# A change to a kernel

A Trainium2 kernel in raw Bass. Each change is traced through the code before it is run; then its result is given, and at the end why.

## The inputs

The reference program's inputs, by name, type and shape:

~~~text
L0_attn_x: float32 [16, 512, 128]
L0_attn_qkv_w: float32 [384, 128]
L0_attn_qkv_b: float32 [384]
L0_attn_proj_w: float32 [128, 128]
L0_attn_proj_b: float32 [128]
L0_ffn_router_w: float32 [160, 128]
L0_ffn_expert_bias: float32 [160]
L0_ffn_w_gate: float32 [160, 64, 128]
L0_ffn_w_down: float32 [160, 128, 64]
L0_ffn_w_gate_shared: float32 [64, 128]
L0_ffn_w_down_shared: float32 [128, 64]
L0_c: float32 [16, 128]
L0_wmod: float32 [128, 768]
~~~

## The kernel

This version passes the check below. Parts that the changes do not touch are left out, as marked.

~~~python
from contextlib import ExitStack
import concourse.bass as bass
import concourse.mybir as mybir
from concourse.alu_op_type import AluOpType as ALU
F32, BF16, I32, U32 = mybir.dt.float32, mybir.dt.bfloat16, mybir.dt.int32, mybir.dt.uint32
ACT = mybir.ActivationFunctionType
AX = mybir.AxisListType
P = 128
NB, S, D = 16, 512, 128
NT = S // P
H, HD = 16, 8
NE, TOPK, INTER = 160, 8, 64
NPAGE = NE + NB * S * TOPK // P
GRP = 4
NGRP = NPAGE // GRP
PCOL = -(-NPAGE // P)
SLOTS = 8
MAXROW = 48
Q_RUNS = ((0, (0, 0, 0)), (3, (1, 1)), (5, (2,)))
K_RUNS = ((0, (0, 1, 2)), (3, (0, 1)), (5, (0,)))
EPS = 1e-5
# ... lines 22 to 32 stand in the diff
    def done(self, ins, name):
        assert self.names[self.k % len(self.names)] == name, (name, self.names[self.k % len(self.names)])
        self.k += 1
        ins.then_inc(self.sem, 1)
    def wait(self, eng, name, n):
        wait(eng, self.sem, n * len(self.names) + self.names.index(name) + 1)
def wait(eng, sem, value):
    if not isinstance(value, int) or value > 0:
        eng.wait_ge(sem, value)
    if not isinstance(value, int) and eng.engine == mybir.EngineType.SP:
        apart(eng)
def apart(eng):
    eng.nop(nofuse=True)
def merge(*streams):
    timed = []
    for order, (steps, start, end, *lag) in enumerate(streams):
        share = (end - start) / len(steps)
        for k, step in enumerate(steps):
            for j, (name, f) in enumerate(step.items()):
                at = start + share * (k + 0.5 + j * (lag[0] if lag else 0.9) / max(len(step) - 1, 1))
                timed.append((at, order, k, j, {name: f}))
    return [t[-1] for t in sorted(timed, key=lambda t: t[:4])]
def run(eng_name, eng, steps):
    for step in steps:
        if eng_name in step:
            step[eng_name](eng)
def build(nc, x, wts, bvec, brow, wexp, wds, const, constb, out):
    with ExitStack() as ctx:
        def sb(name, shape, dt=F32):
            return ctx.enter_context(nc.sbuf_tensor(name, shape, dt))
        def sem(name):
# ... lines 64 to 71 stand in the diff
        w_all = sb("w_all", [P, nw])
        col = {}
        at = 0
# ... lines 75 to 82 left out
        wds_sb = sb("wds_sb", [INTER, D])
        c_all = sb("c_all", [P, const.shape[1]])
        cosT, sinT = c_all[:, 0:S], c_all[:, S:2 * S]
# ... lines 86 to 93 stand in the diff
        masked = sb("masked", [P, 2, S], BF16)
        ones_row = sb("ones_row", [1, P])
# ... lines 96 to 101 left out
        mod = sb("mod", [P, 6, NB])
# ... lines 103 to 107 left out
        vh = sb("vh", [P, NB, S])
        qm = sb("qm", [P, 2, 2, S], BF16)
        km = sb("km", [P, 2, 2, S], BF16)
        qe = sb("qe", [P, 2, 2, S], BF16)
        ke = sb("ke", [P, 2, 2, S], BF16)
# ... lines 113 to 116 left out
        var = sb("var", [P, NT])
        rstd = sb("rstd", [P, NT])
        xn = sb("xn", [P, NT, D])
        hT = sb("hT", [P, S])
        rot_a = sb("rot_a", [P, S])
        rot_b = sb("rot_b", [P, S])
        full = sb("full", [P, S])
        rest = sb("rest", [P, S])
# ... lines 125 to 129 left out
        oT = sb("oT", [P, 2, S])
# ... lines 131 to 133 left out
        onT, att = on_att[:, 0, :], on_att[:, 1, :]
        stat2 = sb("stat2", [P, NT, 6])
        mv2 = sb("mv2", [P, NT, 2])
        var2 = sb("var2", [P, NT])
# ... lines 138 to 155 stand in the diff
            .rearrange("p (k e) -> p k e", k=TOPK)
        page_bc = sb("page_bc", [P, 2, NE])
# ... lines 158 to 168 left out
        bank = [ctx.enter_context(nc.psum_tensor(f"bank{i}", [P, 512], F32)) for i in range(8)]
        MX, ST, PV, MA, MB = bank[0:2], bank[2:5], bank[5], bank[6], bank[7]
        s_const, s_x, s_zero, s_set, s_zfill, s_rest = (
            sem(n) for n in ("s_const", "s_x", "s_zero", "s_set", "s_zfill", "s_rest"))
        s_modd, s_modp, s_moda = sem("s_modd"), sem("s_modp"), sem("s_moda")
        pre_d = Events(sem("pre_d"), ["stats", "aggr", "var", "xn", "q_a", "q_b", "q", "k_a", "k_b", "k", "v"])
        pre_g = Events(sem("pre_g"), ["rstd", "q_rest", "q_3", "k_rest", "k_3"])
        pre_a = Events(sem("pre_a"), ["hT", "q_1", "q_2", "k_1", "k_2"])
        pre_p = Events(sem("pre_p"), ["T", "q_a", "q_b", "k_a", "k_b", "v"])
        s_store = {"q": sem("s_store_q"), "k": sem("s_store_k")}
        s_mxp, s_mxd = sem("s_mxp"), sem("s_mxd")
        fin_d = Events(sem("fin_d"), ["m1", "rest", "m2", "m3"])
        s_finp, s_fina, s_mstore = sem("s_finp"), sem("s_fina"), sem("s_mstore")
        s_ldm = [sem(f"s_ldm{c}") for c in range(4)]
        s_lde = [sem(f"s_lde{c}") for c in range(4)]
        s_exp, s_exa = sem("s_exp"), sem("s_exa")
# ... lines 185 to 201 stand in the diff
                            src[:, :].rearrange("p (o t) -> p o t", o=1).broadcast_to([P, 2, S])).then_inc(s_rest, 16)
        setup = [
            {"sp": lambda e: [
                e.dma_start(xr[:, 0:NT, :], x[0].rearrange("(t p) d -> p t d", p=P)).then_inc(s_x, 16),
                e.dma_start(w_all[:, :], wts).then_inc(s_const, 16),
                e.dma_start(c_all[:, :], const).then_inc(s_const, 16),
                e.dma_start(cb_all[:, :], constb).then_inc(s_const, 16),
                e.dma_start(bv_bc[:, :], bvec.partition_broadcast(P)).then_inc(s_const, 16),
# ... lines 210 to 215 left out
            {"pool": lambda e: [
# ... lines 217 to 219 left out
             "dve": lambda e: [
                e.memset(zerob[:, :], 0.0).then_inc(s_set, 1),
                e.memset(oneb[:, :], 1.0).then_inc(s_set, 1),
                e.memset(mhalf[:, :], -0.5).then_inc(s_set, 1),
                e.memset(ones_row[:, :], 1.0).then_inc(s_set, 1),
                e.memset(zero_row[:, :], 0.0).then_inc(s_set, 1),
                e.memset(fill[:, :], 0.0).then_inc(s_set, 1),
# ... lines 227 to 237 stand in the diff
                               e.tensor_scalar(sig_c[:, :], sig_c[:, :], 1.0, None, ALU.add).then_inc(s_modd, 1),
                               e.wait_ge(s_modd, 1),
                               e.reciprocal(sig_c[:, :], sig_c[:, :]).then_inc(s_modd, 1),
                               e.wait_ge(s_modd, 2),
                               e.tensor_tensor(silu_c[:, :], sig_c[:, :], col["cT"], ALU.mult).then_inc(s_modd, 1)]},
# ... lines 243 to 261 left out
        def xtile(n, t):
            return xr[:, bass.ds(n * NT + t, 1), :].rearrange("p o d -> p (o d)")
        def seq(n):
            return xr[:, bass.ds(n * NT, NT), :]
# ... lines 266 to 271 left out
        ZG = 4
        Z0 = (NE // GRP + S * TOPK // P // GRP) // ZG
# ... lines 274 to 280 stand in the diff
        def clears(n):
            return [{"sp": lambda e, z=z: clear(e, n * ZN + (Z0 - ZN + z))} for z in range(ZN)]
        def pre(n):
            steps = []
            def ln(e):
                if isinstance(n, int):
                    e.wait_ge(s_x, (16, 32, 48, 80)[n])
                pre_d.wait(e, "v", n - 1)
# ... lines 289 to 298 left out
                pre_d.done(e.tensor_scalar(var[:, :], mv[:, :, 1], EPS, None, ALU.add), "var")
# ... lines 300 to 525 left out
        def pair(*units):
            def pe(e):
                for begin, product, _, _ in units:
                    begin(e)
                    product(e, 0)
                for k in range(1, 4):
                    for _, product, n, _ in units:
                        if k < n:
                            product(e, k)
            return pe
# ... lines 536 to 557 left out
                def take(e):
                    e.wait_ge(s_pv, 4 * n + c + 1)
                    wait(e, s_ot, 4 * n + c - 1)
                    e.activation(oT[:, c % 2, :], PV[:, :], ACT.Identity).then_inc(s_ov, 1)
# ... lines 562 to 582 left out
        def core(ne, nm):
# ... lines 584 to 599 left out
            while todo_m or todo_e:
# ... lines 601 to 608 left out
                step = {"pe": pair(*units_m, *units_e)}
# ... lines 610 to 617 left out
                    steps.append(max_end(nm))
                    steps.extend(exp_loads(nm, (0,)))
# ... lines 620 to 626 stand in the diff
            e.indirect_dma_start(
                out=pages, in_=h2[:, t, :], in_offset=None,
                out_offset=bass.IndirectOffsetOnAxis(ap=pos_s[:, t * TOPK + k:t * TOPK + k + 1], axis=0),
            ).then_inc(s_scat, 16)
        def post(n):
            steps = []
            P_, A_, D_, G_ = post_p, post_a, post_d, post_g
# ... lines 634 to 647 left out
            def gate(e):
                P_.wait(e, "proj", n)
                A_.done(e.activation(att, MB[:, :], ACT.Identity, bias=ga_bp[:, bass.ds(n, 1)],
                                     scale=mcol(2, n)), "att")
# ... lines 652 to 659 left out
                D_.done(e.tensor_tensor(seq(n), seq(n), MB[:, :].rearrange("p (t d) -> p t d", d=D), ALU.add), "x1")
# ... lines 661 to 672 left out
                D_.done(e.tensor_scalar(var2[:, :], mv2[:, :, 1], EPS, None, ALU.add), "var")
# ... lines 674 to 712 left out
            def top(e):
                A_.wait(e, "log1", n)
                apart(e)
# ... lines 716 to 728 stand in the diff
            def choose(e):
                D_.wait(e, "cut", n)
                P_.wait(e, "z1", n - 1)
                D_.done(e.tensor_scalar(chosen[:, :, :], logit_cut[:, :, :], NEG, None, ALU.is_equal), "chosen")
            def count(e):
                D_.wait(e, "chosen", n)
# ... lines 735 to 741 stand in the diff
                A_.done(e.activation(sg[:, :, :], v8[:, :, :], ACT.Exp, scale=-1.0), "sig")
            def weigh(e):
                A_.wait(e, "sig", n)
# ... lines 745 to 833 left out
            def back(e):
                D_.wait(e, "zs1", n)
                for t in range(NT):
                    last = e.transpose(MB[:, t * P:(t + 1) * P], h2T[:, t * P:(t + 1) * P], ident)
                P_.done(last, "h2")
# ... lines 839 to 858 stand in the diff
            return [{"pool": lambda e, t=t, k=k: scatter(e, n, t, k)} for t in range(NT) for k in range(TOPK)]
        def turn_a(i, ex_=True, pre_=True, mx_=True, post_=True, scat_=True):
# ... lines 861 to 880 left out
                streams.append((scatters(i - 2), 0.0, 0.8))
# ... lines 882 to 907 stand in the diff
                e.wait_ge(s_ends, 16 * NB),
                wait(e, s_pv, 4 * NB),
# ... lines 910 to 916 stand in the diff
                                 page_no[:, c:c + 1], 0.0, ALU.is_le, ALU.add,
                                 accum_out=small[:, 1, c:c + 1]) for c in range(PCOL)][-1].then_inc(s_tabd, 1),
                e.wait_ge(s_tabd, 1),
                e.scalar_tensor_tensor(out=small[:, 2, :], in0=small[:, 1, :], scalar=-float(NE), in1=small[:, 0, :],
                                       op0=ALU.mult, op1=ALU.add).then_inc(s_tabd, 1),
                e.tensor_scalar(small[:, 3, :], page_no, float(NE), None, ALU.is_lt).then_inc(s_tabd, 1),
                e.wait_ge(s_tabd, 3),
# ... lines 924 to 927 left out
                e.tensor_tensor(small[:, 0, :], small[:, 0, :], small[:, 2, :], ALU.add).then_inc(s_tabd, 1),
                e.wait_ge(s_tabd, 6),
                e.tensor_scalar(table_i[:, :], small[:, 0, :], float(P), float((NE - 1) * P), ALU.mult, ALU.min)
                 .then_inc(s_tabd, 1)]},
            {"sp": lambda e: [
                e.wait_ge(s_tabd, 7),
                e.dma_start(table_d.rearrange("(c p) -> p c", p=P), table_i[:, :],
# ... lines 935 to 1022 stand in the diff
                        last = e.matmul(GT[g % 2][half:half + 64, (j // 2) * P:(j // 2 + 1) * P],
                                        w_in[:, g, j, 0:INTER], x_T[g % 2][:, j * P:(j + 1) * P],
                                        start=True, stop=True)
                    last.then_inc(s_G, 1)
                def silu(e, G=G - 1, g=(g - 1) % 4):
                    e.wait_ge(s_G, G + 1)
                    wait(e, s_Y, G - 1)
                    e.activation(h_g[g % 2], GT[g % 2][:, 0:2 * P], ACT.Silu).then_inc(s_H, 1)
                def down(e, G=G - 2, g=(g - 2) % 4):
                    e.wait_ge(s_H, G + 1)
                    wait(e, s_YD, G - 1)
                    wait(e, s_YA, G - 1)
                    for j in range(GRP):
                        half = 64 * (j % 2)
                        last = e.matmul(YP[g % 2][j % 2][:, (j // 2) * D:(j // 2 + 1) * D],
                                        h_g[g % 2][half:half + 64, (j // 2) * P:(j // 2 + 1) * P],
                                        w_in[half:half + 64, g, j, INTER:WROW], start=True, stop=True)
# ... lines 1040 to 1054 stand in the diff
                if not (first and g < 2):
                    pe.append(down)
                    dve.append(lambda e, f=y_out: f(e, 0, s_YD))
                    act.append(lambda e, f=y_out: f(e, 1, s_YA))
                if not (first and g < 1) and not (end and g > 0):
                    pe.append(gate)
# ... lines 1061 to 1169 stand in the diff
                run(name, e, turn_a(-2, ex_=False, mx_=False, post_=False, scat_=False))
                run(name, e, turn_a(-1, ex_=False, post_=False, scat_=False))
                run(name, e, turn_a(0, post_=False, scat_=False))
                run(name, e, turn_a(1, scat_=False))
                with e.Fori(2, NB - 2) as i:
                    run(name, e, turn_a(i))
                run(name, e, turn_a(NB - 2, pre_=False))
                run(name, e, turn_a(NB - 1, pre_=False, mx_=False))
# ... lines 1178 to 1204 stand in the diff
        block.gpsimd(program("pool"))
        block.tensor(program("pe"))
        block.vector(program("dve"))
        block.scalar(program("act"))
def kernel(L0_attn_x, L0_attn_qkv_w, L0_attn_qkv_b, L0_attn_proj_w, L0_attn_proj_b, L0_ffn_router_w,
# ... lines 1210 to 1217 left out
    h2, par, d = np.arange(8), np.arange(2), np.arange(HD)
# ... lines 1219 to 1222 left out
    wts = np.concatenate([
# ... lines 1224 to 1227 left out
    wexp = np.concatenate([wg, np.concatenate([wd, wd], axis=1)], axis=2).reshape(NE * P, WROW)
    freqs = (1.0 / 10000.0 ** (np.arange(HD // 2, dtype=np.float32) / np.float32(HD // 2))).astype(np.float32)
    angle = np.arange(S, dtype=np.float32)[:, None] * freqs[None, :]
    dd = order % HD
# ... lines 1232 to 1241 stand in the diff
    constb = np.concatenate([np.eye(P), (r < c) + TAKEN * (r == c), np.ones((P, P)), pick_lo, np.roll(pick_lo, P // 2, axis=1), np.tile(late, (2, 1)),
                             np.zeros((P, S - P)),
# ... lines 1244 to 1253 left out
~~~

## The check

Each version is built for the chip and then run in the instruction-level simulator with its race detector on. The run must end, and the outputs must be finite and agree with the reference within bounds. A version can fail by a data race, a semaphore race, a deadlock, NaN or inf, wrong values, a read of memory that it has not written, or a refusal by the build. The simulator fills memory that was never written with NaN and refuses most reads of bytes that still belong to an earlier tile.

## Change 1, to the kernel above

~~~diff
--- before.py
+++ after.py
@@ -22,11 +22,11 @@
 SCALE = 1.0 / HD ** 0.5
 NEG = -3.0e38
 WROW = INTER + D
-BASE, IDS, WTS = D, D + 1, D + 1 + TOPK
-ROW = WTS + TOPK
 TAKEN = float(2 ** 18)
-TAKERS = NB * S * TOPK
-FREE = 4 * GRP * P
+TILES = 8
+BPT = 7
+BODIES = 4
+LONE = NGRP // 4 - BPT * BODIES
 class Events:
     def __init__(self, sem, names):
         self.sem, self.names, self.k = sem, names, 0
@@ -64,8 +64,8 @@
             return ctx.enter_context(nc.semaphore(name))
         qd = nc.dram_tensor("q_stacks", (NB, 2, 64, 8 * S), BF16, kind="Internal").ap()
         kd = nc.dram_tensor("k_stacks", (NB, 2, 64, 8 * S), BF16, kind="Internal").ap()
-        pages = nc.dram_tensor("pages", (NPAGE * P, ROW), F32, kind="Internal").ap()
-        results = nc.dram_tensor("results", (TAKERS + FREE, D), F32, kind="Internal").ap()
+        pages = nc.dram_tensor("pages", (NPAGE * P, D), F32, kind="Internal").ap()
+        results = nc.dram_tensor("results", (NPAGE * P, D), F32, kind="Internal").ap()
         ends_d = nc.dram_tensor("page_ends", (1, NB * NE), F32, kind="Internal").ap()
         table_d = nc.dram_tensor("page_table", (PCOL * P,), I32, kind="Internal").ap()
         nw = wts.shape[1]
@@ -86,8 +86,6 @@
         ident = c_all[:, 2 * S:2 * S + P]
         iota_e = c_all[:, 2 * S + P:2 * S + P + NE]
         page_no = c_all[:, 2 * S + P + NE:2 * S + P + NE + PCOL]
-        o_ = 2 * S + P + NE + PCOL
-        row_0, row_free = c_all[:, o_:o_ + NT], c_all[:, o_ + NT:o_ + NT + GRP]
         cb_all = sb("cb_all", [P, 10 * P], BF16)
         identb, upper, onesb, pick_lo, pick_hi, late = (cb_all[:, i * P:(i + 1) * P] for i in range(6))
         mask_w = cb_all[:, 6 * P:10 * P]
@@ -138,18 +136,18 @@
         rstd2 = sb("rstd2", [P, NT])
         xn2 = sb("xn2", [P, NT, D])
         h2T = sb("h2T", [P, S])
-        h2 = sb("h2", [P, NT, ROW])
+        h2 = sb("h2", [P, NT, D])
         logit = sb("logit", [P, NT, NE])
-        free_rows = sb("free_rows", [P, GRP, ROW])
+        free_rows = sb("free_rows", [P, GRP, D])
         logit_cut = on_att[:, :, :].rearrange("p a t -> p (a t)")[:, 0:NT * NE].rearrange("p (t k) -> p t k", k=NE)
         chosen = sb("chosen", [P, NT, NE], BF16)
         v8 = sb("v8", [P, NT, TOPK])
-        i8 = sb("i8", [P, NT, TOPK], U32)
         pos8 = sb("pos8", [P, NT, TOPK])
-        row_of = sb("row_of", [P, NT])
         sg = sb("sg", [P, NT, TOPK])
         sg_sum = sb("sg_sum", [P, NT])
         pos_s = sb("pos_s", [P, NT * TOPK], U32)
+        pos_all = sb("pos_all", [P, NB, NT * TOPK], U32)
+        wts_all = sb("wts_all", [P, NB, NT * TOPK])
         step_p = sb("step_p", [P, 2, NE])
         place = xn2[:, :, :].rearrange("p t d -> p (t d)")[:, 0:2 * NE].rearrange("p (t k) -> p t k", k=NE)
         junk = on_att[:, :, :].rearrange("p a t -> p (a t)").bitcast(BF16)[:, 0:TOPK * NE] \
@@ -185,17 +183,16 @@
         s_pv, s_ov, s_ot, s_rd, s_on, s_vx = (sem(n) for n in ("s_pv", "s_ov", "s_ot", "s_rd", "s_on", "s_vx"))
         post_p = Events(sem("post_p"), ["onT", "proj", "attT", "h2T", "log0", "log1", "cnt", "bc", "z0", "z1", "h2"])
         post_a = Events(sem("post_a"), ["onT", "att", "h2T", "h2T_keep", "log0", "log1", "sig", "bc", "h2"])
-        post_d = Events(sem("post_d"), ["x1", "stats", "aggr", "var", "xn", "v8", "i8", "cut", "chosen",
+        post_d = Events(sem("post_d"), ["x1", "stats", "aggr", "var", "xn", "v8", "cut", "chosen",
                                         "w1", "w2", "w3", "w4", "w5", "total", "total_i", "full_i", "newp", "endp",
                                         "curd0", "jump0", "jump", "openrow", "filled", "fill", "curd1", "curd2", "cur", "nextp",
                                         "step0", "zs0", "place0", "pos0", "step1", "zs1", "place1", "pos1",
-                                        "pos_s", "base", "ids", "wts", "row_of"])
+                                        "pos_s", "pos_all", "wts"])
         post_g = Events(sem("post_g"), ["rstd"])
         s_scat = sem("s_scat")
         s_ends = sem("s_ends")
         s_tab, s_tabd, s_tabp = sem("s_tab"), sem("s_tabd"), sem("s_tabp")
-        s_out = sem("s_out")
-        SETDONE = 13
+        SETDONE = 9
         def plain_rows(e, n):
             for d, src in ((qd, zerob), (kd, oneb)):
                 e.dma_start(d[bass.ds(n, 1), :, MAXROW:64].rearrange("o a r (g t) -> (r g) (o a) t", t=S),
@@ -227,11 +224,7 @@
                 e.memset(nextp[:, :], float(NE)).then_inc(s_set, 1),
                 e.wait_ge(s_const, 96),
                 e.tensor_copy(cur[:, :], iota_e[0:1, :]).then_inc(s_set, 1),
-                e.tensor_copy(row_of[:, :], row_0).then_inc(s_set, 1),
-                e.memset(free_rows[:, :, 0:BASE], 0.0).then_inc(s_set, 1),
-                e.memset(free_rows[:, :, IDS:WTS], -1.0).then_inc(s_set, 1),
-                e.memset(free_rows[:, :, WTS:ROW], 0.0).then_inc(s_set, 1),
-                e.tensor_copy(free_rows[:, :, BASE], row_free).then_inc(s_set, 1)]},
+                e.memset(free_rows[:, :, :], 0.0).then_inc(s_set, 1)]},
             {"act": lambda e: [e.wait_ge(s_const, 96),
                                e.activation(sig_c[:, :], col["cT"], ACT.Exp, scale=-1.0).then_inc(s_moda, 1)]},
             {"dve": lambda e: [e.wait_ge(s_moda, 1),
@@ -274,7 +267,7 @@
         ZN = S * TOPK // P // GRP // ZG
         def clear(e, z):
             dst = pages[bass.ds(z * (ZG * GRP * P), ZG * GRP * P), :].rearrange("(b p r) c -> p b (r c)", b=ZG, p=P)
-            src = free_rows[:, :, :].rearrange("p (o r) c -> p o (r c)", o=1).broadcast_to([P, ZG, GRP * ROW])
+            src = free_rows[:, :, :].rearrange("p (o r) c -> p o (r c)", o=1).broadcast_to([P, ZG, GRP * D])
             e.dma_start(dst, src).then_inc(s_zfill, 16)
         def first_clears():
             return [{"sp": lambda e, z=z: [e.wait_ge(s_set, SETDONE), clear(e, z)]} for z in range(Z0)]
@@ -620,7 +613,7 @@
             return steps + todo + (exp_loads(nm, (1,)) if nm is not None else [])
         def scatter(e, n, t, k):
             if t == 0 and k == 0:
-                post_d.wait(e, "wts", n)
+                post_d.wait(e, "pos_s", n)
                 post_a.wait(e, "h2", n)
                 wait(e, s_zfill, 16 * (Z0 + ZN * n))
                 apart(e)
@@ -716,13 +709,9 @@
                 for t in range(NT):
                     last = e.max(v8[:, t, :], logit[:, t, :])
                 D_.done(last, "v8")
-            def top_at(e):
+            def cut(e):
                 D_.wait(e, "v8", n)
                 apart(e)
-                for t in range(NT):
-                    last = e.max_index(i8[:, t, :], v8[:, t, :], logit[:, t, :])
-                D_.done(last, "i8")
-            def cut(e):
                 for t in range(NT):
                     last = e.match_replace(logit_cut[:, t, :], v8[:, t, :], logit[:, t, :], NEG)
                 D_.done(last, "cut")
@@ -735,7 +724,7 @@
                 for t in range(NT):
                     last = e.matmul(MB[0:1, 0:NE], onesb[:, 0:1], chosen[:, t, :], start=(t == 0), stop=(t == NT - 1))
                 P_.done(last, "cnt")
-            steps += [{"dve": top}, {"dve": top_at}, {"dve": cut}, {"dve": choose, "pe": count}]
+            steps += [{"dve": top}, {"dve": cut}, {"dve": choose, "pe": count}]
             def sig(e):
                 D_.wait(e, "v8", n)
                 D_.wait(e, "wts", n - 1)
@@ -839,20 +828,18 @@
             def back_keep(e):
                 P_.wait(e, "h2", n)
                 wait(e, s_scat, 16 * NT * TOPK * n)
-                A_.done(e.activation(h2[:, :, 0:D], MB[:, :].rearrange("p (t d) -> p t d", d=D), ACT.Identity), "h2")
+                A_.done(e.activation(h2[:, :, :], MB[:, :].rearrange("p (t d) -> p t d", d=D), ACT.Identity), "h2")
             steps.append({"pe": back, "act": back_keep})
             def keep(e):
                 D_.wait(e, "pos1", n)
                 wait(e, s_scat, 16 * NT * TOPK * n)
                 D_.done(e.tensor_scalar(pos_s[:, :], pos8[:, :, :].rearrange("p t k -> p (t k)"), -TAKEN, None, ALU.add), "pos_s")
-                D_.done(e.tensor_copy(h2[:, :, BASE], row_of[:, :]), "base")
-                D_.done(e.tensor_scalar(h2[:, :, IDS:WTS], i8[:, :, :], float(P), None, ALU.mult), "ids")
+                D_.done(e.tensor_scalar(pos_all[:, bass.ds(n, 1), :].rearrange("p o k -> p (o k)"),
+                                        pos8[:, :, :].rearrange("p t k -> p (t k)"), -TAKEN, None, ALU.add), "pos_all")
                 D_.done(e.scalar_tensor_tensor(
-                    out=h2[:, :, WTS:ROW], in0=sg[:, :, :], scalar=2.5,
+                    out=wts_all[:, bass.ds(n, 1), :].rearrange("p o (t k) -> p (o t) k", k=TOPK), in0=sg[:, :, :], scalar=2.5,
                     in1=sg_sum[:, :].rearrange("p (t o) -> p t o", o=1).broadcast_to([P, NT, TOPK]),
                     op0=ALU.mult, op1=ALU.mult), "wts")
-                D_.wait(e, "base", n)
-                D_.done(e.tensor_scalar(row_of[:, :], row_of[:, :], float(S * TOPK), None, ALU.add), "row_of")
             steps.append({"dve": keep})
             return steps
         def scatters(n):
@@ -882,26 +869,24 @@
             return merge(*streams)
         small = sb("small", [P, 4, PCOL])
         tab = qm[0:1, :, :, :].rearrange("p a h t -> p (a h t)").bitcast(I32)[:, 0:PCOL * P]
-        page_expert = km[:, :, :, :].rearrange("p a h t -> p (a h t)").bitcast(F32)[:, 0:NPAGE]
         table_i = sb("table_i", [P, PCOL], I32)
         arena = prob[:, :, :].rearrange("p a b -> p (a b)")
         ends_bc = arena[:, 0:NB * NE]
         ends_junk = arena[:, NB * NE:4 * NB * NE].bitcast(BF16).rearrange("p (c e) -> p c e", c=PCOL)
         w_in = arena[:, 0:4 * GRP * WROW].rearrange("p (g j w) -> p g j w", g=4, j=GRP)
-        o_ = 2 * NB * NE
+        o_ = 4 * GRP * WROW
+        x_in = arena[:, o_:o_ + 4 * GRP * D].rearrange("p (g j c) -> p g j c", g=4, j=GRP)
+        o_ += 4 * GRP * D
         x_T = [arena[:, o_ + i * 512:o_ + (i + 1) * 512] for i in range(2)]
         h_g = [arena[:, o_ + 1024 + i * 256:o_ + 1024 + (i + 1) * 256] for i in range(2)]
-        x_in = arena[:, o_ + 1536:o_ + 1536 + 4 * GRP * ROW].rearrange("p (g j c) -> p g j c", g=4, j=GRP)
+        gb_bc = arena[:, 8192:8192 + NB * D].rearrange("p (n d) -> p n d", d=D)
         y_sb = v_ext[:, :, :, :].rearrange("p t h d -> p (t h d)").rearrange("p (g j d) -> p g j d", g=4, j=GRP)
-        hit, hit_k, hit_w = (sb(n, [P, GRP, TOPK]) for n in ("hit", "hit_k", "hit_w"))
-        rank_of = sb("rank_of", [P, GRP])
-        free_set = sb("free_set", [P, GRP])
-        w_of = sb("w_of", [P, 4, GRP])
-        res_row = sb("res_row", [P, 4, GRP], U32)
+        y8 = vh[:, :, :].rearrange("p n t -> p (n t)").rearrange("p (i k d) -> p i k d", i=TILES, k=TOPK)
+        o_sb = oT[:, :, :].rearrange("p a t -> p (a t)").rearrange("p (i d) -> p i d", d=D)
+        s_wl = [sem(f"s_wl{g}") for g in range(4)]
         s_xl = [sem(f"s_xl{g}") for g in range(4)]
         s_ys = [sem(f"s_ys{g}") for g in range(4)]
         s_T, s_XT, s_G, s_H, s_Y, s_YD, s_YA = (sem(n) for n in ("s_T", "s_XT", "s_G", "s_H", "s_Y", "s_YD", "s_YA"))
-        own_d = Events(sem("own_d"), ["hit", "hit_k", "hit_w", "rank", "set", "w", "place", "row"])
         LAST = NB - 1
         table = [
             {"sp": lambda e: [
@@ -910,7 +895,7 @@
                 e.dma_start(ends_bc, ends_d[0, :].partition_broadcast(P)).then_inc(s_tab, 16)]},
             {"dve": lambda e: [
                 e.wait_ge(s_tab, 16),
-                post_d.wait(e, "row_of", LAST),
+                post_d.wait(e, "wts", LAST),
                 [e.tensor_scalar(ends_junk[:, c, :], ends_bc, page_no[:, c:c + 1], 0.0, ALU.is_le, ALU.add,
                                  accum_out=small[:, 0, c:c + 1]) for c in range(PCOL)],
                 [e.tensor_scalar(junk[:, c, 0:NB], ends_bc.rearrange("p (n k) -> p n k", k=NE)[:, :, NE - 1],
@@ -935,88 +920,123 @@
                             allow_slow_non_contiguous=True).then_inc(s_tab, 16),
                 e.wait_ge(s_tab, 32),
                 e.dma_start(tab[:, :], table_d.rearrange("(o c) -> o c", o=1)).then_inc(s_tab, 16),
-                e.dma_start(page_expert.bitcast(I32), table_d[0:NPAGE].partition_broadcast(P)).then_inc(s_tab, 16),
-                e.wait_ge(s_tab, 64),
-                e.wait_ge(s_scat, 16 * NT * TOPK * NB)]},
-            {"dve": lambda e: [
-                e.wait_ge(s_tab, 64),
-                e.tensor_copy(page_expert, page_expert.bitcast(I32)).then_inc(s_tabd, 1)]},
+                e.wait_ge(s_tab, 48)]},
         ]
+        s_gbd, s_gbp, s_gba = (sem(n) for n in ("s_gbd", "s_gbp", "s_gba"))
+        s_shu, s_sha, s_shd, s_shg, s_shx = (sem(n) for n in ("s_shu", "s_sha", "s_shd", "s_shg", "s_shx"))
+        ones_sq = xn[:, 0, :]
+        diag4 = xn2[:, :, :]
+        def gate_step(q):
+            def dg(e):
+                if q == 0:
+                    pre_p.wait(e, "v", LAST)
+                    e.memset(ones_sq, 1.0).then_inc(s_gbd, 1)
+                else:
+                    e.wait_ge(s_gbp, q)
+                for a in range(4):
+                    last = e.tensor_scalar(diag4[:, a, :], ident, mod[:, 5, 4 * q + a:4 * q + a + 1], None, ALU.mult)
+                last.then_inc(s_gbd, 1)
+            def mm(e):
+                if q == 0:
+                    post_a.wait(e, "h2", LAST)
+                else:
+                    e.wait_ge(s_gba, q)
+                e.wait_ge(s_gbd, q + 2)
+                e.matmul(MB[:, :], ones_sq, diag4.rearrange("p a d -> p (a d)"),
+                         start=True, stop=True).then_inc(s_gbp, 1)
+            def take(e):
+                if q == 0:
+                    e.wait_ge(s_tabd, 1)
+                e.wait_ge(s_gbp, q + 1)
+                e.activation(gb_bc[:, 4 * q:4 * q + 4, :].rearrange("p a d -> p (a d)"), MB[:, :],
+                             ACT.Identity).then_inc(s_gba, 1)
+            return {"dve": dg, "pe": mm, "act": take}
+        gates = [gate_step(q) for q in range(4)]
+        hs = [rot_a, rot_b]
+        sh_tmp = [full, rest]
+        def shared():
+            steps = []
+            for n in range(NB):
+                b = n % 2
+                def up(e, n=n, b=b):
+                    if n == 0:
+                        e.wait_ge(s_fina, NB)
+                    wait(e, s_sha, n - 1)
+                    e.matmul(bank[2 * b][0:INTER, :], col["wgs"], vh[:, n, :], start=True, stop=True).then_inc(s_shu, 1)
+                def act(e, n=n, b=b):
+                    e.wait_ge(s_shu, n + 1)
+                    wait(e, s_shd, n - 1)
+                    e.activation(hs[b][0:INTER, :], bank[2 * b][0:INTER, :], ACT.Silu).then_inc(s_sha, 1)
+                def down(e, n=n, b=b):
+                    e.wait_ge(s_sha, n + 1)
+                    wait(e, s_shg, n - 1)
+                    for t in range(NT):
+                        last = e.matmul(bank[2 * b + 1][:, t * D:(t + 1) * D], hs[b][0:INTER, t * P:(t + 1) * P],
+                                        wds_sb[:, :], start=True, stop=True)
+                    last.then_inc(s_shd, 1)
+                def add(e, n=n, b=b):
+                    if n == 0:
+                        e.wait_ge(s_gba, 4)
+                    e.wait_ge(s_shd, n + 1)
+                    wait(e, s_shx, n - 1)
+                    e.tensor_tensor(sh_tmp[b].rearrange("p (t d) -> p t d", d=D),
+                                    bank[2 * b + 1][:, :].rearrange("p (t d) -> p t d", d=D),
+                                    gb_bc[:, n:n + 1, :].broadcast_to([P, NT, D]), ALU.mult).then_inc(s_shg, 1)
+                    e.wait_ge(s_shg, n + 1)
+                    e.tensor_tensor(seq(n), seq(n), sh_tmp[b].rearrange("p (t d) -> p t d", d=D), ALU.add) \
+                     .then_inc(s_shx, 1)
+                steps.append({"pe": up, "act": act})
+                steps.append({"pe": down, "dve": add})
+            return [steps[0]] + [st for n in range(1, NB) for st in (steps[2 * n], steps[2 * n - 1])] + [steps[-1]]
         TX, GT, YP = bank[0:2], bank[2:4], [bank[4:6], bank[6:8]]
-        def b_group(k, g):
-            return 4 * k + g
-        def b_rows(G):
-            return pages[bass.ds(G * GRP * P, GRP * P), :].rearrange("(j p) d -> p j d", p=P)
-        def b_load(k):
-            def f(e):
-                _, wrow = nc.values_load_multi_w_load_instructions(
-                    tab[0:1, bass.ds(k * 4 * GRP, 4 * GRP)], engines=[mybir.EngineType.SP],
-                    min_val=0, max_val=(NE - 1) * P,
-                    skip_runtime_bounds_check_because="every entry is a count, at least 0, and cut at the last expert")
+        def b_rows(d, G):
+            return d[bass.ds(G * GRP * P, GRP * P), :].rearrange("(j p) d -> p j d", p=P)
+        def b_load(e, k):
+            _, wrow = nc.values_load_multi_w_load_instructions(
+                tab[0:1, bass.ds(k * 4 * GRP, 4 * GRP)], engines=[mybir.EngineType.SP],
+                min_val=0, max_val=(NE - 1) * P,
+                skip_runtime_bounds_check_because="every entry is a count, at least 0, and cut at the last expert")
+            def weights(g):
+                for j in range(GRP):
+                    e.dma_start(w_in[:, g, j, :], wexp[bass.ds(wrow[g * GRP + j], P), :]).then_inc(s_wl[g], 16)
+            def rows_in(g):
+                e.dma_start(x_in[:, g, :, :], b_rows(pages, 4 * k + g)).then_inc(s_xl[g], 16)
+            if isinstance(k, int) and k == 0:
                 for g in range(4):
-                    G = b_group(k, g)
-                    wait(e, s_Y, G - 3)
-                    own_d.wait(e, "row", G - 4)
-                    e.dma_start(x_in[:, g, :, :], b_rows(G)).then_inc(s_xl[g], 16)
-                    for j in range(GRP):
-                        e.dma_start(w_in[:, g, j, :], wexp[bass.ds(wrow[g * GRP + j], P), :]).then_inc(s_xl[g], 16)
-            return {"sp": f}
-        def b_scatter(k):
-            def f(e):
+                    weights(g)
+                e.wait_ge(s_scat, 16 * NT * TOPK * NB)
                 for g in range(4):
-                    G = b_group(k, g)
-                    wait(e, s_YD, G + 1)
-                    wait(e, s_YA, G + 1)
-                    apart(e)
-                    for j in range(GRP):
-                        e.indirect_dma_start(
-                            out=results, in_=y_sb[:, g, j, :], in_offset=None,
-                            out_offset=bass.IndirectOffsetOnAxis(ap=res_row[:, g, j:j + 1], axis=0),
-                        ).then_inc(s_ys[g], 16)
-            return {"pool": f}
-        XL = 16 * (GRP + 1)
+                    rows_in(g)
+            else:
+                for g in range(4):
+                    e.wait_ge(s_Y, 4 * k + g - 3)
+                    weights(g)
+                    rows_in(g)
+                    y_store(e, k - 1, g)
+        def y_store(e, k, g):
+            G = 4 * k + g
+            e.wait_ge(s_YD, G + 1)
+            e.wait_ge(s_YA, G + 1)
+            apart(e)
+            e.dma_start(b_rows(results, G), y_sb[:, g, :, :]).then_inc(s_ys[g], 16)
         def b_steps(k, which):
             steps = []
             for g in which:
-                G = b_group(k, g)
+                G = 4 * k + g
                 first = isinstance(k, int) and k == 0
                 def tr(e, G=G, g=g):
-                    e.wait_ge(s_xl[g], XL * (k + 1))
+                    e.wait_ge(s_xl[g], 16 * (k + 1))
                     wait(e, s_XT, G - 1)
                     for j in range(GRP):
-                        last = e.transpose(TX[g % 2][:, j * P:(j + 1) * P], x_in[:, g, j, 0:D], ident)
+                        last = e.transpose(TX[g % 2][:, j * P:(j + 1) * P], x_in[:, g, j, :], ident)
                     last.then_inc(s_T, 1)
                 def xt(e, G=G, g=g):
                     e.wait_ge(s_T, G + 1)
                     wait(e, s_G, G - 1)
                     e.tensor_copy(x_T[g % 2], TX[g % 2][:, :]).then_inc(s_XT, 1)
-                def own(e, G=G, g=g, k=k):
-                    x_hit = page_expert[:, bass.ds(G * GRP, GRP)].rearrange("p (j o) -> p j o", o=1) \
-                        .broadcast_to([P, GRP, TOPK])
-                    own_d.wait(e, "row", G - 1)
-                    e.wait_ge(s_xl[g], XL * (k + 1))
-                    own_d.done(e.tensor_tensor(hit[:, :, :], x_in[:, g, :, IDS:WTS], x_hit, ALU.is_equal), "hit")
-                    own_d.wait(e, "hit", G)
-                    own_d.done(e.tensor_tensor(
-                        hit_k[:, :, :], hit[:, :, :],
-                        iota_e[:, 0:TOPK].rearrange("p (o k) -> p o k", o=1).broadcast_to([P, GRP, TOPK]), ALU.mult),
-                        "hit_k")
-                    own_d.done(e.tensor_tensor(hit_w[:, :, :], hit[:, :, :], x_in[:, g, :, WTS:ROW], ALU.mult), "hit_w")
-                    own_d.wait(e, "hit_k", G)
-                    own_d.done(e.tensor_reduce(rank_of[:, :], hit_k[:, :, :], AX.X, ALU.add), "rank")
-                    own_d.done(e.tensor_scalar(free_set[:, :], x_in[:, g, :, BASE], float(TAKERS), float(g * GRP * P),
-                                               ALU.is_ge, ALU.mult), "set")
-                    own_d.wait(e, "hit_w", G)
-                    wait(e, s_YD, G - 3)
-                    wait(e, s_YA, G - 3)
-                    own_d.done(e.tensor_reduce(w_of[:, g, :], hit_w[:, :, :], AX.X, ALU.add), "w")
-                    own_d.wait(e, "set", G)
-                    own_d.done(e.tensor_tensor(rank_of[:, :], rank_of[:, :], free_set[:, :], ALU.add), "place")
-                    own_d.wait(e, "place", G)
-                    wait(e, s_ys[g], 16 * GRP * k)
-                    own_d.done(e.tensor_tensor(res_row[:, g, :], rank_of[:, :], x_in[:, g, :, BASE], ALU.add), "row")
-                def gate(e, G=G - 1, g=(g - 1) % 4):
+                def gate(e, G=G - 1, g=(g - 1) % 4, loads=k + 1 if g >= 1 else k):
                     e.wait_ge(s_XT, G + 1)
+                    e.wait_ge(s_wl[g], 16 * GRP * loads)
                     wait(e, s_H, G - 1)
                     for j in range(GRP):
                         half = 64 * (j % 2)
@@ -1040,15 +1060,13 @@
                     last.then_inc(s_Y, 1)
                 def y_out(e, par, s_mine, G=G - 2, g=(g - 2) % 4, stores=k if g >= 2 else k - 1):
                     e.wait_ge(s_Y, G + 1)
-                    own_d.wait(e, "w", G)
-                    wait(e, s_ys[g], 16 * GRP * stores)
-                    for j in range(par, GRP, 2):
-                        dst, src = y_sb[:, g, j, :], YP[g % 2][par][:, (j // 2) * D:(j // 2 + 1) * D]
-                        if par == 0:
-                            last = e.tensor_scalar(dst, src, w_of[:, g, j:j + 1], None, ALU.mult)
-                        else:
-                            last = e.activation(dst, src, ACT.Identity, scale=w_of[:, g, j:j + 1])
-                    last.then_inc(s_mine, 1)
+                    wait(e, s_ys[g], 16 * stores)
+                    dst = y_sb[:, g, par::2, :]
+                    src = YP[g % 2][par][:, 0:2 * D].rearrange("p (j d) -> p j d", d=D)
+                    if par == 0:
+                        e.tensor_copy(dst, src).then_inc(s_mine, 1)
+                    else:
+                        e.activation(dst, src, ACT.Identity).then_inc(s_mine, 1)
                 step = {}
                 pe, dve, act = [], [], []
                 end = isinstance(k, int) and k == NGRP // 4
@@ -1061,109 +1079,93 @@
                     act.append(silu)
                 if not end:
                     pe.append(tr)
-                    dve += [xt, own]
+                    dve.append(xt)
                 for name, fs in (("pe", pe), ("dve", dve), ("act", act)):
                     step[name] = lambda e, fs=fs: [f(e) for f in fs]
                 steps.append(step)
             return steps
-        y8 = [arena[:, i * NT * TOPK * D:(i + 1) * NT * TOPK * D] for i in range(2)]
-        gb_bc = arena[:, 2 * NT * TOPK * D:2 * NT * TOPK * D + NB * D].rearrange("p (n d) -> p n d", d=D)
-        total_y = [b[:, :, :, :].rearrange("p a h t -> p (a h t)").bitcast(F32)[:, 0:NT * D] for b in (qe, ke)]
-        o_sb = [hT, full]
-        hs = att[0:INTER, :]
-        s_gbd, s_gbp, s_gba = (sem(n) for n in ("s_gbd", "s_gbp", "s_gba"))
-        s_sum, s_tot, s_gated, s_fin, s_shp, s_sha = (
-            sem(n) for n in ("s_sum", "s_tot", "s_gated", "s_fin", "s_shp", "s_sha"))
-        s_y8 = [sem("s_y8_0"), sem("s_y8_1")]
-        s_o = [sem("s_o0"), sem("s_o1")]
-        ones_sq = sb("ones_sq", [P, P])
-        diag4 = xn2[:, :, :]
-        def gates():
-            steps = [{"dve": lambda e: [e.memset(ones_sq[:, :], 1.0).then_inc(s_gbd, 1)]}]
-            for q in range(4):
-                def dg(e, q=q):
-                    if q:
-                        e.wait_ge(s_gbp, q)
-                    for a in range(4):
-                        last = e.tensor_scalar(diag4[:, a, :], ident, mod[:, 5, 4 * q + a:4 * q + a + 1], None, ALU.mult)
-                    last.then_inc(s_gbd, 1)
-                def mm(e, q=q):
-                    e.wait_ge(s_gbd, q + 2)
-                    e.wait_ge(s_YA, NGRP)
-                    if q:
-                        e.wait_ge(s_gba, q)
-                    e.matmul(bank[7][:, :], ones_sq[:, :], diag4.rearrange("p a d -> p (a d)"),
-                             start=True, stop=True).then_inc(s_gbp, 1)
-                def take(e, q=q):
-                    e.wait_ge(s_gbp, q + 1)
-                    e.activation(gb_bc[:, 4 * q:4 * q + 4, :].rearrange("p a d -> p (a d)"), bank[7][:, :],
-                                 ACT.Identity).then_inc(s_gba, 1)
-                steps.append({"dve": dg, "pe": mm, "act": take})
-            return steps
-        def shared(n, b):
-            def up(e):
-                wait(e, s_sha, n - 1)
-                e.matmul(bank[2 * b][0:INTER, :], col["wgs"], vh[:, bass.ds(n, 1), :].rearrange("p o t -> p (o t)"),
-                         start=True, stop=True).then_inc(s_shp, 1)
-            def act(e):
-                e.wait_ge(s_shp, 2 * n + 1)
-                e.activation(hs, bank[2 * b][0:INTER, :], ACT.Silu).then_inc(s_sha, 1)
-            def down(e):
-                e.wait_ge(s_sha, n + 1)
-                wait(e, s_tot, n - 1)
-                for t in range(NT):
-                    last = e.matmul(bank[2 * b + 1][:, t * D:(t + 1) * D], hs[:, t * P:(t + 1) * P], wds_sb[:, :],
-                                    start=True, stop=True)
-                last.then_inc(s_shp, 1)
-            return {"pe": lambda e: [up(e), down(e)], "act": act}
-        def y8_load(n, b, k):
-            def f(e):
-                wait(e, s_sum, n - 1)
-                e.dma_start(y8[b].rearrange("p (t r) -> p t r", t=NT),
-                            results[bass.ds(n * S * TOPK, S * TOPK), :].rearrange("(t p k) d -> p t (k d)", t=NT, p=P)) \
-                 .then_inc(s_y8[b], 16)
-            return {"sp": f}
-        def sums(n, b, k):
-            def total_(e):
-                e.wait_ge(s_y8[b], 16 * (k + 1))
-                wait(e, s_gated, n - 1)
-                e.tensor_reduce(total_y[b].rearrange("p (t d) -> p t d", d=D),
-                                y8[b].rearrange("p (t k d) -> p t d k", t=NT, k=TOPK), AX.X, ALU.add).then_inc(s_sum, 1)
-                e.wait_ge(s_sum, n + 1)
-                e.wait_ge(s_shp, 2 * n + 2)
-                e.tensor_tensor(total_y[b], total_y[b], bank[2 * b + 1][:, :], ALU.add).then_inc(s_tot, 1)
-            def gate(e):
-                wait(e, s_tot, n + 1)
-                wait(e, s_o[b], 16 * k)
-                e.tensor_tensor(o_sb[b].rearrange("p (t d) -> p t d", d=D), total_y[b].rearrange("p (t d) -> p t d", d=D),
-                                gb_bc[:, bass.ds(n, 1), :].broadcast_to([P, NT, D]), ALU.mult).then_inc(s_gated, 1)
-                wait(e, s_gated, n + 1)
-                e.tensor_tensor(o_sb[b].rearrange("p (t d) -> p t d", d=D), o_sb[b].rearrange("p (t d) -> p t d", d=D),
-                                seq(n), ALU.add).then_inc(s_fin, 1)
-            def put(e):
-                wait(e, s_fin, n + 1)
-                e.dma_start(out[bass.ds(n, 1)].rearrange("o (t p) d -> (o p) t d", p=P),
-                            o_sb[b].rearrange("p (t d) -> p t d", d=D)).then_inc(s_o[b], 16)
-            return {"dve": total_, "pool": gate}, {"sp": put}
-        def stage_c(e, name):
+        s_gt = [sem(f"s_gt{i}") for i in range(TILES)]
+        s_o = [sem(f"s_o{i}") for i in range(TILES)]
+        sum_d = Events(sem("sum_d"), ["mul", "sum", "gate", "fin"])
+        def gathers(e, n):
+            ready = NE // GRP // 4 + 2 * (n + 1)
+            for g in range(4):
+                e.wait_ge(s_ys[g], 16 * ready)
+            for t in range(NT):
+                i, T = (n * NT + t) % TILES, n * NT + t
+                sum_d.wait(e, "sum", T - TILES)
+                for k in range(TOPK):
+                    e.indirect_dma_start(
+                        out=y8[:, i, k, :], out_offset=None, in_=results[0:ready * 4 * GRP * P, :],
+                        in_offset=bass.IndirectOffsetOnAxis(ap=pos_all[:, n, t * TOPK + k:t * TOPK + k + 1], axis=0),
+                    ).then_inc(s_gt[i], 16)
+        def combine(e, m, i):
+            n, t, T = 2 * m + i // 4, i % 4, TILES * m + i
+            weights = wts_all[:, bass.ds(n, 1), t * TOPK:(t + 1) * TOPK].rearrange("p o (k c) -> p (o k) c", c=1)
+            e.wait_ge(s_gt[i], 16 * TOPK * (m + 1))
+            sum_d.done(e.tensor_tensor(y8[:, i, :, :], y8[:, i, :, :], weights.broadcast_to([P, TOPK, D]), ALU.mult), "mul")
+            sum_d.wait(e, "mul", T)
+            wait(e, s_o[i], 16 * m)
+            sum_d.done(e.tensor_reduce(o_sb[:, i, :], y8[:, i, :, :].rearrange("p k d -> p d k"), AX.X, ALU.add), "sum")
+            sum_d.wait(e, "sum", T)
+            sum_d.done(e.tensor_tensor(o_sb[:, i, :], o_sb[:, i, :],
+                                       gb_bc[:, bass.ds(n, 1), :].rearrange("p o d -> p (o d)"), ALU.mult), "gate")
+            sum_d.wait(e, "gate", T)
+            sum_d.done(e.tensor_tensor(o_sb[:, i, :], o_sb[:, i, :], xtile(n, t), ALU.add), "fin")
+        def put(e, m, i):
+            sum_d.wait(e, "fin", TILES * m + i)
+            e.dma_start(out[bass.ds(2 * m + i // 4, 1), (i % 4) * P:(i % 4 + 1) * P, :].rearrange("o p d -> p (o d)"),
+                        o_sb[:, i, :]).then_inc(s_o[i], 16)
+        def body(e, name, m):
+            ks = [LONE + BPT * m + q for q in range(BPT)]
+            if name == "sp":
+                for q, k in enumerate(ks):
+                    b_load(e, k)
+                    if not isinstance(m, int):
+                        put(e, m - 1, q)
+                        if q == BPT - 1:
+                            put(e, m - 1, q + 1)
+            if name in ("pe", "act", "dve"):
+                steps = [st for k in ks for st in b_steps(k, range(4))]
+                for at, step in enumerate(steps):
+                    run(name, e, [step])
+                    if name == "dve" and at % 7 in (3, 6):
+                        combine(e, m, 2 * (at // 7) + (at % 7 == 6))
+        def experts(e, name):
+            if name == "sp":
+                for k in range(2):
+                    b_load(e, k)
+                with e.Fori(2, LONE) as k:
+                    b_load(e, k)
+            if name in ("pe", "dve", "act"):
+                for k in range(2):
+                    run(name, e, b_steps(k, range(4)))
+                with e.Fori(2, LONE) as k:
+                    run(name, e, b_steps(k, range(4)))
+            if name == "pool":
+                e.wait_ge(s_shd, NB)
+                for n in range(NB):
+                    gathers(e, n)
+            else:
+                body(e, name, 0)
+                with e.Fori(1, BODIES) as m:
+                    body(e, name, m)
             if name == "sp":
                 for g in range(4):
-                    e.wait_ge(s_ys[g], 16 * GRP * NGRP // 4)
-                run(name, e, [y8_load(0, 0, 0), y8_load(1, 1, 0)])
-            if name == "pool":
-                e.wait_ge(s_gba, 4)
-            def pair(k, more=True):
-                for b in range(2):
-                    n = 2 * k + b
-                    sum_, put = sums(n, b, k)
-                    run(name, e, [shared(n, b), sum_] + ([y8_load(n + 2, b, k + 1)] if more else []) + [put])
-            pair(0)
-            with e.Fori(1, NB // 2 - 1) as k:
-                pair(k)
-            pair(NB // 2 - 1, more=False)
-            if name == "sp":
-                for b in range(2):
-                    e.wait_ge(s_o[b], 16 * NB // 2)
+                    y_store(e, NGRP // 4 - 1, g)
+                for i in range(TILES):
+                    put(e, BODIES - 1, i)
+                with e.Fori(BODIES, NB // 2) as m:
+                    for i in range(TILES):
+                        put(e, m, i)
+                for i in range(TILES):
+                    e.wait_ge(s_o[i], 16 * NB // 2)
+            if name in ("pe", "dve", "act"):
+                run(name, e, b_steps(NGRP // 4, range(2)))
+            if name == "dve":
+                with e.Fori(BODIES, NB // 2) as m:
+                    for i in range(TILES):
+                        combine(e, m, i)
         def program(name):
             def f(e):
                 run(name, e, setup)
@@ -1178,27 +1180,9 @@
                 run(name, e, merge((post(NB - 1), 0.0, 1.0), (scatters(NB - 2), 0.0, 0.8)))
                 run(name, e, scatters(NB - 1))
                 run(name, e, table)
-                if name == "sp":
-                    run(name, e, [b_load(0)])
-                    with e.Fori(1, NGRP // 4) as k:
-                        run(name, e, [b_load(k)])
-                if name == "pool":
-                    run(name, e, [b_scatter(0)])
-                    with e.Fori(1, NGRP // 4) as k:
-                        run(name, e, [b_scatter(k)])
-                if name in ("pe", "dve", "act"):
-                    if name == "pe":
-                        e.wait_ge(s_tabd, 7)
-                        post_d.wait(e, "zs1", LAST)
-                        pre_d.wait(e, "v", LAST)
-                    if name in ("dve", "act"):
-                        e.wait_ge(s_tabd, 8)
-                    run(name, e, b_steps(0, range(4)))
-                    with e.Fori(1, NGRP // 4) as k:
-                        run(name, e, b_steps(k, range(4)))
-                    run(name, e, b_steps(NGRP // 4, range(2)))
-                run(name, e, gates())
-                stage_c(e, name)
+                run(name, e, gates)
+                run(name, e, merge((shared(), 0.0, 1.0)))
+                experts(e, name)
             return f
         block = ctx.enter_context(nc.Block())
         block.sync(program("sp"))
@@ -1232,10 +1216,7 @@
     cos = np.cos(angle).astype(np.float32).T[dd % (HD // 2)]
     sin = np.sin(angle).astype(np.float32).T[dd % (HD // 2)] * np.where(dd < HD // 2, -1.0, 1.0)[:, None]
     page_no = np.arange(PCOL)[None, :] * P + np.arange(P)[:, None]
-    row_0 = (np.arange(NT)[None, :] * P + np.arange(P)[:, None]) * TOPK
-    row_free = TAKERS + np.arange(GRP * P).reshape(P, GRP)
-    const = np.concatenate([cos, sin, np.eye(P), np.tile(np.arange(NE), (P, 1)), page_no, row_0, row_free],
-                           axis=1).astype(np.float32)
+    const = np.concatenate([cos, sin, np.eye(P), np.tile(np.arange(NE), (P, 1)), page_no], axis=1).astype(np.float32)
     r, c = np.arange(P)[:, None], np.arange(P)[None, :]
     pick_lo = np.tile(np.eye(P // 2, P), (2, 1))
     late = np.where((P // 2 + np.arange(P // 2))[:, None] > np.arange(P)[None, :], -1e9, 0.0)
~~~

### Trace

1. Hunks in order.
 - Constants: ROW and its columns go; TILES=8, BPT=7, BODIES=4, LONE=NGRP//4-28.
 - `pages` and `results` become (NPAGE*P, D).
 - `row_0`, `row_free`, `i8`, `row_of` go; `h2` and `free_rows` narrow to D; `pos_all` and `wts_all` come.
 - `post_d` names change; SETDONE 13 to 9; setup fills shrink; `clear` uses D.
 - `scatter` waits "pos_s"; `top_at` goes; `keep` writes `pos_all` and `wts_all`.
 - Arena layout moves; `y8` lies on `vh`, `o_sb` on `oT`; `s_wl` is new.
 - Table loses `page_expert` and the `s_scat` wait.
 - Gates and `shared` run before the experts, in banks 7 and 0 to 3.
 - `b_load`, `y_store`, `gathers`, `combine`, `put`, `body` replace the scatter and stage C.
 - Host constants drop the two row tables.

2. Sizes. NPAGE = 160 + 512 = 672, NGRP = 168, NGRP//4 = 42, LONE = 14. Chunks 0..13 run alone and 14 + 7m + q for m = 0..3 covers 14..41. PCOL = 6. All 42 chunks are covered once.

3. Does SETDONE=9 match? Six memsets from `zerob` to `fill`, then `nextp`, `cur`, `free_rows` make 9. The old list gave 6+2+5 = 13, so the count closes.

4. Are the `post_d` names met in order? `keep` does "pos_s", "pos_all", "wts" as the list ends; `cut` follows "v8". `pos_s` is rewritten only after `wait(e, s_scat, 16 * NT * TOPK * n)`, so the earlier wait in `scatter` is enough.

5. Arena. `w_in` is 0..3072, `x_in` 3072..5120, `x_T` 5120..6144, `h_g` 6144..6656, `gb_bc` 8192..10240. `ends_junk` spans 2560..10240 and overlaps `gb_bc`. ACT's first `take` waits `s_tabd` 1, which the last DVE table scan raises. SP loads weights after `s_tabd` 7. The old `gb_bc` ended at 10240 as well, so the arena is long enough.

6. Gates and `shared`. PE waits `s_gbd` 2, which DVE raises after its last "v"; VectorE is strict FIFO by the Trainium skill's PSUM page, so the removed "v" wait is covered. PE itself waits "zs1" in `back`. For `shared`, PE runs up0, up1, down0, up2, down1. `up(n)` reuses a bank after `s_sha` n-1, `act(n)` reuses `hs` after `s_shd` n-1, `down(n)` after `s_shg` n-1, `add(n)` after `s_shx` n-1. Each is exactly the use two trips back. Nothing circular here.

7. Aliases. `y8` has 8*8*128 = 8192 words, equal to NB*S of `vh`. Pool waits `s_shd` NB, after every `up` read. `o_sb` has 1024 words, equal to `oT`; DVE writes it only after `s_gt`, hence after PE's earlier reads.

8. Weights and rows. `gate` at step g=0 belongs to chunk k-1 and waits 64*k; at g≥1 it waits 64*(k+1). Reloading group g waits `s_Y` 4k+g-3, which is `down` of group 4(k-1)+g. No early overwrite.

9. Are gathers fed in time? `ready` = 10 + 2(n+1): 12 for n=0, 42 for n=15. Body 0 needs 12 and 14 chunks; chunk 13 is stored while SP loads chunk 14. Bodies 1, 2 and 3 need at most 18, 22 and 26, below their first chunks 21, 28 and 35. This side does not stall. `s_ys` waits are unambiguous, since `y_out` waits for the preceding store of its slot.

10. Does `combine` wait for a `put` that SP can reach? In body m ≥ 1, SP runs `b_load(e, k)` to its end and then `put(e, m - 1, q)`. DVE's `combine(e, m, i)` contains `wait(e, s_o[i], 16 * m)`, so it needs `put(m-1, i)`. The combines fall after steps 3, 6, 10, 13, 17, 20, 24, 27 for i = 0..7.

11. What does `b_load` at offset q need from DVE? For g=3 it calls `y_store(e, k - 1, 3)`, with `e.wait_ge(s_YD, G + 1)` and G = 4(k-1)+3. Relative to the body's first step that group is 4q-1. `y_out` takes `G=G - 2`, so DVE handles it at relative step 4q+1. Therefore `put(m-1, q)` is issued only after DVE has run step 4q+1.
 - i=0: needs step 1, combine after 3.
 - i=1: needs 5, after 6.
 - i=2: needs 9, after 10.
 - i=3: needs 13, after 13; `run` of the step precedes `combine`, so it holds.
 - i=4: needs 17, after 17; it holds.
 - i=5: needs 21, but the combine sits after step 20.

12. Trip m=1, i=5 in real numbers. k = 14+7+5 = 26. DVE finishes step 20, whose `tr` group is 104 and whose `y_out` group is 102, so `s_YD` = 103. It enters `combine(1, 5)`: at%7 = 6 and 2*(20//7)+1 = 5. After "mul" it waits `s_o[5]` ≥ 16. Body 0 issued no put, because `m` is an int there. The only source of the first 16 is `put(0, 5)` after `b_load(26)`. SP in that load reaches g=3 and waits `s_YD` ≥ 4*25+3+1 = 104. The 104th increment is `y_out` of group 103, at DVE step 21, behind the blocked combine.

13. Could another path raise either count? `s_YD` is raised only in `y_out` on DVE, and DVE issues its stream in order. `s_o[5]` is raised only in `put` on SP, and the trailing puts come after the body loop. The gather for tile 13 does complete, so DVE really arrives at this wait. PE may finish `down` of group 103, yet that raises `s_Y`, not `s_YD`. The cycle is closed. i=6 has the same fault: it needs step 25 and sits after 24; i=7 needs 25 and sits after 27.

14. Remaining places. Sixteen row registers per `b_load` now occur in seven unrolled loads; how the builder allots them is not shown. SBUF growth is about 2.3 KiB and the total cannot be formed. Neither carries a finding.

15. Weighing. Up to and through body 0 every wait is met in the printed lines. In the first dynamic trip of `body`, DVE waits for SP's `put(0, 5)` while SP waits for DVE's next `y_out`, on every schedule. The forecast is a hang in trip m=1.

Verdict before the run: it deadlocks (chance of passing: 4 in 100).

### Result

The version deadlocked.

~~~text
DeadlockException: Deadlock detected!
simulate(): machine quiescent with 6 timeline(s) still parked — deadlock:
  Core 0: DVE waits for SP, SP waits for DVE.
  The program has branches, so an instruction said to be still to come may never run.
  Core 0: DVE is stuck at I-13006 (TensorReduce, kernel.py:1109): s_o5 (Sem186) is 0 and must be >= 16. SP I-3293 (DMACopy, kernel.py:1117) would add 16, but comes 5 instructions after I-3279, where SP is stuck; 2 more instructions would add to it.
  Core 0: SP is stuck at I-3279 (EventSemaphore, just before kernel.py:1021): s_YD (Sem163) is 103 and must be >= 104. DVE I-12593 (TensorCopy, kernel.py:1067) adds 1 on each pass of its loop, and DVE is stuck in that loop at I-13006; 29 more instructions would add to it.
  Core 0: PL is stuck at I-4838 (RegisterMove, just before kernel.py:1098): sum_d (Sem189) is 53 and must be >= 54. DVE I-12630 (TensorTensor, kernel.py:1106) adds 1 on each pass of its loop, and DVE is stuck in that loop at I-13006; 63 more instructions would add to it.
  Core 0: PE is stuck at I-10062 (EventSemaphore, just before kernel.py:1043): s_XT (Sem159) is 105 and must be >= 106. DVE I-12598 (TensorCopy, kernel.py:1036) adds 1 on each pass of its loop, and DVE is stuck in that loop at I-13006; 27 more instructions would add to it.
  Core 0: ACT is stuck at I-14961 (EventSemaphore, just before kernel.py:1050): s_G (Sem160) is 105 and must be >= 106. PE I-9516 (Matmult, kernel.py:1043) adds 1 on each pass of its loop, and PE is stuck in that loop at I-10062; 28 more instructions would add to it.
~~~

## Trying a fix

Step 12 found it: `s_o5` 0 of 16 is DVE's wait in `combine(1, 5)`, `s_YD` 103 of 104 is SP's in `b_load(26)`. The repair must issue each `put(m - 1, q)` before the load that needs DVE's next step.

~~~diff
--- before.py
+++ after.py
@@ -1121,9 +1121,9 @@
             if name == "sp":
                 for q, k in enumerate(ks):
-                    b_load(e, k)
                     if not isinstance(m, int):
                         put(e, m - 1, q)
                         if q == BPT - 1:
                             put(e, m - 1, q + 1)
+                    b_load(e, k)
             if name in ("pe", "act", "dve"):
                 steps = [st for k in ks for st in b_steps(k, range(4))]
~~~

`put(m - 1, q)` now follows only the load at q-1, hence DVE step 4q-3: 17 for i=5, 21 for i=6 and i=7, before combines after 20, 24 and 27. Each put waits for a "fin" that DVE reaches using loads of body m-1 alone, so no new cycle appears. No count or space changes. The remaining risk is a fault in later trips, the tail or the values, which the deadlock hid. Chance of passing: 83 in 100.

The patched version passed the check.

The run confirms that the reordered loop in `body` ends without deadlock, race or wrong values in the simulator; the patched version was not run on a chip. It cures the fault. It gives up starting the load at offset q ahead of `put(m - 1, q)`. "The repair must issue each" put earlier is too strict: by the counts of step 11, setting combines 5 and 6 after steps 21 and 25 would break the cycle as well, though that was not run. "loads of body m-1 alone" is too narrow: "fin" also rests on earlier loads and Pool's gathers.

## Why change 1 failed

The deciding rule, from the code and the message, is that SP and DVE each held the other's awaited increment behind their own wait. Before the change, `put` ran in `stage_c`, after SP's last expert load, so no store of a result stood behind a wait for a later expert step. A chip would hang too: the Trainium skill's PSUM page gives VectorE a strict FIFO queue, and its hang page names unsatisfiable waits as a cause.

The trace in hindsight. Steps 11 to 13 decided it. `sum_d` at 53 also fits their account: 13 tiles of 4 events plus one "mul".

The end of step 13, by the rule of step 11, also put a second fault at i = 6. It was not reached in the failing run; the order in the patched version removes it too.

Step 14 left the row registers open: the failing version reached the simulator, and the patched version's pass settles that doubt. Its 2.3 KiB of growth recounts to 2320 bytes per partition. The finding rested on no left-out line.

To carry over. When an in-order queue's stores are interleaved with another engine's compute steps, compute for each store the last compute step its preceding waits require, and compare it with the step behind which the consumer of that store's semaphore sits. Do this for every offset: here 0 to 4 and 7 held, and 5 and 6 each failed by one step.
